# A change to a kernel

A Trainium2 kernel in raw Bass. Each change is traced through the code before it is run; then its result is given, and at the end why.

## The inputs

The reference program's inputs, by name, type and shape:

~~~text
x: float32 [12500, 64]
src: int32 [200000]
dst: int32 [200000]
edge_attr_16: float32 [200000, 16]
edge_attr_32: float32 [200000, 32]
edge_weight: float32 [200000]
L1_gnn_u: float32 [16, 1]
L1_gnn_W1: float32 [97, 128]
L1_gnn_b1: float32 [128]
L1_gnn_W2: float32 [128, 64]
L1_gnn_b2: float32 [64]
L2_gnn_W1: float32 [64, 64]
L2_gnn_b1: float32 [64]
L2_gnn_W2: float32 [64, 64]
L2_gnn_b2: float32 [64]
L3_gnn_W_node: float32 [64, 64]
L3_gnn_W_edge: float32 [16, 4]
L3_gnn_attn_src: float32 [4, 16]
L3_gnn_attn_dst: float32 [4, 16]
L3_gnn_ln_gamma: float32 [64]
L3_gnn_ln_beta: float32 [64]
~~~

## The kernel

This version passes the check below. Parts that the changes do not touch are left out, as marked.

~~~python
import concourse.bass as bass
from concourse import mybir
from contextlib import ExitStack
P = 128
N_NODES, N_EDGES, D = 12500, 200000, 64
KN = -(-N_NODES // P)
NP = KN * P
J = 16
Q = 4
NB = -(-N_EDGES // (P * 2 * J))
L = NB * 2 * J
R = 4
NBLK = 2 * NB
CHUNKS = tuple((c, min(c + P, L)) for c in range(0, L, P))
TURNS, REST = NBLK // R, NBLK % R
EP = P * L
E32, E16, HEADS, HID = 32, 16, 4, 128
HD = D // HEADS
LOW = 128
HIGH = NP // LOW
TW = D + E32 + 1
W01 = D + 2 * E32
W3 = D + HEADS
W3S = D + 2 * HEADS
HS = HD + 1
GT = 4
PARTS = ((0, 28), (28, 56), (56, 84), (84, KN))
# ... lines 28 to 33 left out
ADDED = {
    "state": 2 * NB, "stored0": 16 * NB, "stored1": 16 * NB,
# ... lines 36 to 39 left out
    "lifted": NBLK,
    "onehots": 2 * NB, "onehots_used": 2 * NB, "flag": 1, "flagrow": 1, "chain": (J - 1) * NBLK,
}
PASSES, CONVS = ("src", "c1", "c2", "at"), ("c1", "c2", "at")
ORDER = dict.fromkeys(ADDED, PASSES)
ORDER.update(dict.fromkeys((*(f"gathered{r}" for r in range(R)), "table", "table_out", "chain"),
                           CONVS))
ORDER["lifted"] = ("c1", "c2")
ORDER.update(dict.fromkeys(("onehots", "onehots_used"), ("dst", "src")))
ORDER.update(dict.fromkeys(("flag", "flagrow"), ("dst", "src")))
def upto(stage, name):
    return ORDER[name].index(stage) * ADDED[name]
# ... lines 52 to 65 left out
NORM_STEPS = ("centre", "square", "var", "scale")
# ... lines 67 to 78 left out
class Steps:
# ... lines 80 to 83 left out
    def done(self, ins):
        ins.then_inc(self.sem, 1)
# ... lines 86 to 93 left out
def program(nc, a, out):
    with ExitStack() as ctx:
        def sb(name, shape, dt=f32):
            return ctx.enter_context(nc.sbuf_tensor(name, shape, dt))
        def ps(name, shape):
            return ctx.enter_context(nc.psum_tensor(name, shape, f32))
# ... lines 100 to 104 left out
        adst_at_start = dram("adst_at_start", (EP, HEADS))
# ... lines 106 to 110 left out
        table = {"c1": dram("table_c1", (NP, D)), "c2": dram("table_c2", (NP, D)),
                 "at": dram("table_at", (NP, W3))}
        adst_table = dram("adst_table", (NP, HEADS))
        bound = {(o, w): dram(f"{w}_{o}", (HIGH, LOW)) for o in ("src", "dst") for w in ("start", "end")}
        x = sb("x", [P, KN * D])
        hrows = sb("hrows", [P, KN * W3])
# ... lines 117 to 120 left out
        digits = {(o, w): sb(f"{w}_{o}", [P, L + J], bf16) for o in ("src", "dst") for w in ("hi", "lo")}
        same_dst = sb("same_dst", [P, L])
# ... lines 123 to 132 left out
        conv_rows = hrows[:, KN * HEADS:KN * HEADS + KN * D]
        before = sb("before", [P, P])
        after = sb("after", [P, P])
# ... lines 136 to 140 left out
        nstart = {o: sb(f"nstart_{o}", [P, KN]) for o in ("src", "dst")}
        nend = {o: sb(f"nend_{o}", [P, KN]) for o in ("src", "dst")}
        has = {o: sb(f"has_{o}", [P, KN]) for o in ("src", "dst")}
        end_i = {o: sb(f"end_i_{o}", [P, KN], i32) for o in ("src", "dst")}
# ... lines 145 to 148 left out
        flagrow = {o: sb(f"flagrow_{o}", [P, P]) for o in ("src", "dst")}
# ... lines 150 to 159 left out
        first_end = {o: sb(f"first_end_{o}", [P, 1]) for o in ("src", "dst")}
        fix_from = {o: sb(f"fix_from_{o}", [P, 1], i32) for o in ("src", "dst")}
        fix_to = {o: sb(f"fix_to_{o}", [P, 1], i32) for o in ("src", "dst")}
        fix_tmp = sb("fix_tmp", [P, 2])
        fix_rows = sb("fix_rows", [P, W01])
        fix_exp = sb("fix_exp", [P, 2 * HEADS])
# ... lines 166 to 176 left out
        wedge = sb("wedge", [P, J // 2 * HEADS])
# ... lines 178 to 182 left out
        first_adst = sb("first_adst", [P, HEADS])
# ... lines 184 to 188 left out
        def carve(tensor, parts, dt=f32):
            at, got = 0, {}
            for name, size in parts:
                got[name] = tensor[:, at:at + size]
                at += size
            assert at <= tensor.shape[1], at
            return got
        cut = carve(arena_b, [("onehot", 2 * J * (LOW + HIGH) // 2), *((f"rows{r}", J * TW) for r in range(R)),
# ... lines 197 to 204 left out
        hi_in = [cut[f"hi{h}"].bitcast(bf16)[0:HIGH, :] for h in range(2)]
        early = carve(arena_a, [("zeros", J * D), ("ih", Q * HIGH // 2), ("il", Q * LOW // 2),
                                ("xs0", J * D), ("xs1", J * D), ("xb0", J * D), ("xb1", J * D),
                                ("ids0", J * P), ("ids1", J * P), ("hi_t1", J * P)])
        ranking = carve(hrows, [("snap0", J * LOW), ("snap1", J * LOW), ("hi_t0", J * P)])
# ... lines 210 to 215 left out
        hi_turned = early["hi_t1"].bitcast(bf16)[:, 0:len(CHUNKS) * P]
        zeros = early["zeros"]
        xs = [early[f"xs{h}"].rearrange("p (j f) -> p j f", f=D) for h in range(2)]
        xb = [early[f"xb{h}"].rearrange("p (j f) -> p j f", f=D) for h in range(2)]
        iota_hi = early["ih"].bitcast(bf16).rearrange("p (n t) -> p n t", t=Q)
        iota_lo = early["il"].bitcast(bf16).rearrange("p (n t) -> p n t", t=Q)
        def in_groups(table):
            return table.rearrange("p (g n) t -> p g n t", g=1).to_broadcast([P, J // Q, table.shape[1], Q])
        def spread(digit, n):
            return digit.rearrange("p (g o t) -> p g o t", o=1, t=Q).to_broadcast([P, J // Q, n, Q])
        def one(onehot, k):
            return onehot[:, k // Q, :, k % Q]
        late = carve(hrows, [(f"tb{h}", J * TW) for h in range(R)])
        tb = [late[f"tb{h}"].rearrange("p (j f) -> p j f", f=TW) for h in range(R)]
# ... lines 230 to 253 stand in the diff
                S[name] = sem(name)
            return S[name]
        mrep = chunk_max_t[:, 0:W3S]
        work = carve(arena_b, [("t0", GT * P), ("t1", GT * P), ("r0", GT * P), ("r1", GT * P),
                               ("y", PK * D), ("y1", PK * D), ("s", PK * D), ("adst", KN * HEADS), ("e", PK * HEADS)])
        block = ctx.enter_context(nc.Block())
        def by_head(rows3):
            return rows3[:, :, 0:W3].rearrange("p k (c d) -> p k c d", d=HS)
        def slots(name):
            return late[name].rearrange("p (c j) -> p c j", j=J + 1)
        def rows_of(dram_ap, w):
            return dram_ap[0:EP, :].rearrange("(p l) w -> p (l w)", p=P)
# ... lines 266 to 270 left out
        def _(sp):
            src_v = a["src"].rearrange("(p l) -> p l", p=P)
            dst_v = a["dst"].rearrange("(p l) -> p l", p=P)
# ... lines 274 to 285 left out
            sp.dma_start(rows_of(adst_at_start, HEADS).rearrange("p (n z) -> p n z", n=7),
                         bf(zeros[:, 0:L * HEADS // 7], 7)).then_inc(s("zeroed"), 16)
            for g, rows_g in states.items():
# ... lines 289 to 303 left out
            for two in range(2):
                half = slice(two * D, (two + 1) * D)
                sp.dma_start(wc["c1"][half, half], a["L2_W1"]).then_inc(wl, 16)
                sp.dma_start(wc["c2"][half, half], a["L2_W2"]).then_inc(wl, 16)
                sp.dma_start(wc["at"][half, half], a["W_node"]).then_inc(wl, 16)
                sp.dma_start(bc1[half, :], col(a["L2_b1"])).then_inc(wl, 16)
            sp.dma_start(bc2[:, :], rep(a["L2_b2"])).then_inc(wl, 16)
            sp.wait_ge(s("wedge_zero"), 1)
            for j in range(J // 2):
                sp.dma_start(wedge[j * E16:(j + 1) * E16, j * HEADS:(j + 1) * HEADS], a["W_edge"])\
# ... lines 314 to 320 left out
            for to, held in ((ids_rows, ids_turned), (hi_rows, hi_turned)):
                sp.dma_start(to[0:whole, :].rearrange("(c t) p -> t c p", t=P),
                             held[:, 0:whole].rearrange("t (c p) -> t c p", p=P)).then_inc(s("ids_out"), 16)
                sp.dma_start(to[whole:L, :], held[0:rest, whole:whole + P]).then_inc(s("ids_out"), 16)
            for n, o in enumerate(("dst", "src")):
# ... lines 326 to 343 left out
            for n in range(NBLK):
# ... lines 345 to 355 left out
            load_a32(NBLK - 1)
            for n in range(NBLK, NBLK + R):
# ... lines 358 to 366 left out
            def body(i, blocks=R, more=True):
                for h in range(blocks):
                    if more:
                        if later(i) or h >= 2:
                            sp.wait_ge(s("state"), i * R + h - 1)
# ... lines 372 to 374 left out
            def write_src(b, h):
                sp.wait_ge(s("state"), b + 1)
# ... lines 377 to 388 left out
            def write(i, h, g, w):
                sp.wait_ge(s("state"), upto(g, "state") + i * 2 + h + 1)
# ... lines 391 to 397 left out
            for g, w in (("c1", D), ("c2", D), ("at", W3S)):
                tw = W3 if g == "at" else D
                for p in range(len(PARTS)):
                    c0, c1 = columns(p)
                    sp.wait_ge(s("table"), upto(g, "table") + p + 1)
# ... lines 403 to 406 left out
                if g == "at":
                    sp.dma_start(adst_table.rearrange("(p k) w -> p (k w)", p=P), work["adst"])\
                      .then_inc(s("adst_table_out"), 16)
                    sp.wait_ge(s("adst_scattered"), 16 * KN)
                    sp.dma_start(arena_b[:, 0:L * HEADS], rows_of(adst_at_start, HEADS))\
# ... lines 412 to 415 left out
                if g == "at":
                    for n in range(3):
                        load_a16(n)
                    for n in range(NBLK):
                        write(n // 2, n % 2, g, w)
                        if n + 3 < NBLK:
# ... lines 422 to 432 left out
        def _(pool):
# ... lines 434 to 454 left out
            first_ends("dst", dst_i[:, 1:2])
            for n in range(NBLK):
# ... lines 457 to 464 left out
            def node_states(g, w, o):
                for h in range(2):
                    pool.wait_ge(s(f"stored{h}"), upto(g, f"stored{h}") + 16 * NB)
                pool.indirect_dma_start(out=fix_rows[:, 0:w], out_offset=None, in_=states[g],
                                        in_offset=AT(ap=fix_from[o][:, 0:1], axis=0)).then_inc(s("fix_in"), 16)
                pool.wait_ge(s("chunk_end"), upto(g, "chunk_end") + 1)
                pool.wait_ge(s("fixed"), upto(g, "fixed") + 1)
# ... lines 472 to 474 left out
                pool.wait_ge(s("fix_out"), upto(g, "fix_out") + 16)
# ... lines 476 to 486 left out
            for g, w in (("c1", D), ("c2", D), ("at", W3)):
                if g == "at":
                    for p in range(len(PARTS)):
                        pool.wait_ge(s("table"), upto("at", "table") + p + 1)
                        for k in range(*columns(p)):
                            pool.indirect_dma_start(out=adst_at_start, out_offset=AT(ap=start_i[:, k:k + 1], axis=0),
                                                    in_=work["adst"][:, k * HEADS:(k + 1) * HEADS], in_offset=None,
                                                    bounds_check=EP - 1, oob_is_err=False)\
                                .then_inc(s("adst_scattered"), 16)
                    pool.wait_ge(s("adst_table_out"), 16)
                    pool.indirect_dma_start(out=first_adst[:, :], out_offset=None, in_=adst_table,
                                            in_offset=AT(ap=dst_i[:, 1:2], axis=0))\
                        .then_inc(s("first_adst_in"), 16)
                pool.wait_ge(s("table_out"), upto(g, "table_out") + 16 * len(PARTS))
# ... lines 501 to 507 stand in the diff
                    for k in range(J):
                        pool.indirect_dma_start(out=gb[r][:, k * w:(k + 1) * w], out_offset=None, in_=table[g],
                                                in_offset=AT(ap=src_i[:, n * J + k:n * J + k + 1], axis=0))\
                            .then_inc(s(f"gathered{r}"), 16)
                node_states(g, W3S if g == "at" else D, "dst")
        roots = [0]
        def rstd(act, p):
            c0, c1 = columns(p)
            roots[0] += 1
            act.wait_ge(s("var"), roots[0])
            act.activation(stat2[:, c0:c1], stat2[:, c0:c1], ACT.Sqrt).then_inc(s("root"), 1)
        def turned_act(act, g, p, i):
            n, rows_in, q = turned_size(g, p, i), (3 * E32 if g == "mlp" else P), (FIRST[g, p] + i) % 2
            act.wait_ge(s("turned"), FIRST[g, p] + i + 1)
            to, got = work[f"t{q}"][0:rows_in, 0:n * P], bank[1 + q][0:rows_in, 0:n * P]
            if g == "c2":
                ins = act.activation(to, got, ACT.Relu, bias=bc1[:, 0:1])
            else:
                ins = act.activation(to, got, ACT.Copy)
            ins.then_inc(s("group_t"), 1)
        def hidden_act(act, p, i):
            n, at = groups(p)[i][1], FIRST_MLP["mlp", p] + i
            act.wait_ge(s("mlp_hid"), at + 1)
            act.activation(work[f"r{at % 2}"][:, 0:n * P], bank[3 + at % 2][:, 0:n * P], ACT.Relu, bias=b1[:, 0:1])\
# ... lines 532 to 535 left out
        def lift(act, g):
            for n in range(NBLK):
                h, r = n % 2, n % R
                act.wait_ge(s(f"gathered{r}"), upto(g, f"gathered{r}") + (n // R + 1) * (16 * J))
                if n >= 2:
                    act.wait_ge(s("state"), upto(g, "state") + n - 1)
                for m in range(2):
                    ins = act.activation(lifted_rows[h][m][:, :], gb[r][:, m * 512:(m + 1) * 512], ACT.Copy)
                ins.then_inc(s("lifted"), 1)
        def attention_act(act):
            def mask_of(n):
                act.activation(msk[n % 2][:, 0:HEADS * (J + 1)].rearrange("p (c j) -> p c j", j=J + 1)[:, :, 1:J + 1],
                               bf(same_dst[:, n * J:(n + 1) * J], HEADS), ACT.Copy).then_inc(s("at_mask"), 1)
            def edges_turned(n):
                act.wait_ge(s("edges_turned"), n + 1)
# ... lines 551 to 559 stand in the diff
                        act.wait_ge(s("at_args"), n)
                    mask_of(n + 1)
# ... lines 562 to 570 stand in the diff
            act.wait_ge(s("at_fix_args"), 1)
            act.activation(fix_exp[:, :], fix_exp[:, :], ACT.Exp).then_inc(s("at_fix_exp"), 1)
        @block.scalar
        def _(act):
            for c, (t0, t1) in enumerate(CHUNKS):
                w = t1 - t0
                act.wait_ge(s("ids_spread"), 2 * c + 1)
                act.activation(ids_turned[0:w, c * P:(c + 1) * P], bank[1 + c % 3][0:w, 0:P], ACT.Copy)\
                    .then_inc(s("ids_copied"), 1)
                act.wait_ge(s("ids_spread"), 2 * c + 2)
                act.activation(hi_turned[0:w, c * P:(c + 1) * P], bank[4 + c % 3][0:w, 0:P], ACT.Copy)\
                    .then_inc(s("ids_copied"), 1)
            act.wait_ge(s("w_loaded"), 16)
            act.activation(decay[:, :], decay[:, :], ACT.Exp, scale=-1.0).then_inc(s("decay_ready"), 1)
            def snapped(n):
                act.wait_ge(s("hist_added"), n + 1)
                for q in range(J // Q):
                    ins = act.activation(snap[n % 2][:, q * Q * LOW:(q + 1) * Q * LOW], hist4[q], ACT.Copy)
                ins.then_inc(s("snap_ready"), 1)
            def hi_t_of(n):
# ... lines 591 to 594 left out
                act.activation(hi_t[n % 2], digit, ACT.Relu, bias=ones[0:HIGH, 0:1], scale=-1.0)\
# ... lines 596 to 598 left out
            for n in range(NBLK):
                if n + 1 < NBLK:
# ... lines 601 to 604 left out
                for k in range(J):
# ... lines 606 to 608 left out
                    ins = act.activation(rows[n % R][:, k, 0:D], xb[n % 2][:, k, :], ACT.Copy, scale=decay[:, t:t + 1])
                ins.then_inc(s("scaled"), 1)
# ... lines 611 to 638 left out
        def _(pe):
            for n, o in enumerate(("dst", "src")):
                if n == 0:
                    pe.wait_ge(s("consts"), 1)
                    pe.wait_ge(s("ids_ready"), 1)
                    for c, (t0, t1) in enumerate(CHUNKS):
                        if c >= 3:
                            pe.wait_ge(s("ids_copied"), 2 * (c - 3) + 2)
                        pe.matmul(bank[1 + c % 3][0:t1 - t0, 0:P], src_f[:, t0:t1], ident[:, :], start=True, stop=True,
                                  is_transpose=True).then_inc(s("ids_spread"), 1)
                        pe.matmul(bank[4 + c % 3][0:t1 - t0, 0:P], digits["src", "hi"][:, t0:t1], ident_b[:, :],
# ... lines 650 to 653 left out
                streams = 1 if o == "dst" else J
                if o == "dst":
# ... lines 656 to 659 left out
                def body(i):
                    for h in range(2):
                        pe.wait_ge(s("onehots"), upto(o, "onehots") + i * 2 + h + 1)
                        for k in range(J):
                            last = pe.matmul(hist[k % streams], one(oh_hi[h], k), one(oh_lo[h], k), start=False, stop=False)
                        last.then_inc(s("onehots_used"), 1)
                turns(pe, body)
                if o == "dst":
                    last = pe.matmul(hist[0], zero_b[:, 0:HIGH], zero_b[:, 0:LOW], start=False, stop=True)
                else:
                    for q in range(J // Q):
                        last = pe.matmul(hist4[q], zero_b[:, 0:HIGH], bf(zero_b[:, 0:LOW], Q), start=False, stop=True)
                last.then_inc(s("hist_ready"), 1)
# ... lines 673 to 675 left out
                if o == "dst":
# ... lines 677 to 680 left out
            for q in range(J // Q):
                last = pe.matmul(hist4[q], ident[0:HIGH, 0:HIGH], bases[:, q * Q * LOW:(q + 1) * Q * LOW], start=True,
                                 stop=True)
            last.then_inc(s("hist_added"), 1)
            for n in range(NBLK):
# ... lines 686 to 688 left out
                for k in range(J):
                    last = pe.matmul(hist[k], one(oh_hi[h], k), one(oh_lo[h], k), start=False, stop=True,
                                     skip_group_check=True)
                last.then_inc(s("hist_added"), 1)
                pe.wait_ge(s("hi_t_ready"), n + 1)
                for q in range(J // Q):
                    if n:
                        pe.wait_ge(s("selected"), (n - 1) * (J // Q) + q + 1)
                    for k in range(q * Q, (q + 1) * Q):
                        at = slice(k * P, (k + 1) * P)
                        last = pe.matmul(p_cnt[q][:, k % Q * P:(k % Q + 1) * P], hi_t[h][:, at], snap[h][:, at],
                                         start=True, stop=True)
                    last.then_inc(s("counted"), 1)
            def flagrow_src():
                pe.wait_ge(s("flag"), upto("src", "flag") + 1)
                pe.matmul(p_small[:, 128:256], ones[:, :], diag[:, :], start=True, stop=True)\
                  .then_inc(s("flagrow"), 1)
            def carries(g, w):
                pe.wait_ge(s("chunk_end"), upto(g, "chunk_end") + 1)
# ... lines 708 to 714 left out
                pe.wait_ge(s("carry_t"), upto(g, "carry_t") + 1)
# ... lines 716 to 724 left out
            def turn_group(g, p, i):
# ... lines 726 to 729 left out
                for t in range(n):
                    rows_in = source(g, c0 + t * (1 if g == "mlp" else 2))
                    last = pe.matmul(bank[1 + q][0:rows_in.shape[1], t * P:(t + 1) * P], rows_in, ident[:, :],
                                     start=True, stop=True, is_transpose=True)
                last.then_inc(s("turned"), 1)
            def dense(g, p):
# ... lines 736 to 738 left out
                for i in range(len(groups(p))):
# ... lines 740 to 742 left out
                    if g == "mlp":
                        m = FIRST_MLP[g, p] + i
                        pe.matmul(bank[3 + m % 2][:, 0:n * P], w1[:, :], turned, start=True, stop=True)\
# ... lines 746 to 753 left out
                    for t in range(n):
                        w_out = w.shape[1]
                        last = pe.matmul(bank[5 + at % 2][:, t * w_out:(t + 1) * w_out], turned[:, t * P:(t + 1) * P], w[:, :],
                                         start=True, stop=True)
                    last.then_inc(s("prod"), 1)
# ... lines 759 to 769 left out
            half = J // 2 * E16
            def turn_edges(n):
# ... lines 772 to 775 left out
                for m in range(2):
                    last = pe.matmul(p_turned[h][:, m * P:(m + 1) * P], a16[h][:, m * half:(m + 1) * half], ident[:, :],
                                     start=True, stop=True, is_transpose=True)
                last.then_inc(s("edges_turned"), 1)
            pe.wait_ge(s("at_begun"), 1)
            pe.wait_ge(s("wedge_in"), 16 * (J // 2))
            for n in range(NBLK):
# ... lines 783 to 786 left out
                for m in range(2):
                    last = pe.matmul(p_score[n % 2][:, m * J // 2 * HEADS:(m + 1) * J // 2 * HEADS],
                                     a16t[n % 2][:, m * P:(m + 1) * P], wedge[:, :], start=True, stop=True)
                last.then_inc(s("edges_scored"), 1)
            carries("at", W3S)
        @block.vector
        def _(v):
            chain = [0]
            def link(ins):
                chain[0] += 1
                ins.then_inc(s("v_chain"), 1)
                v.wait_ge(s("v_chain"), chain[0])
# ... lines 799 to 819 left out
            for o, ids in (("dst", dst_i[:, 1:L + 1]), ("src", src_in)):
                link(v.tensor_scalar(t_i, ids, LOW - 1, None, ALU.bitwise_and))
                link(v.tensor_copy(digits[o, "lo"][:, 0:L], t_i))
                link(v.tensor_scalar(t_i, ids, -LOW, None, ALU.bitwise_and))
                link(v.tensor_copy(digits[o, "hi"][:, 0:L], t_i))
                for w in ("hi", "lo"):
                    link(v.memset(digits[o, w][:, L:L + J], 0.0))
# ... lines 827 to 829 left out
            link(v.tensor_tensor(same_dst[:, :], dst_i[:, 1:L + 1], dst_i[:, 0:L], ALU.is_equal))
# ... lines 831 to 848 left out
            def of_dst():
                link(v.tensor_tensor(degree[:, :], nend["dst"][:, :], nstart["dst"][:, :], ALU.subtract))
                link(v.tensor_scalar(degree[:, :], degree[:, :], 1.0, None, ALU.add))
                tell("degree_ready")
                link(v.tensor_scalar(tmpk[:, :], has["dst"][:, :], -NOWHERE, NOWHERE, ALU.mult, ALU.add))
                link(v.tensor_tensor(tmpk[:, :], tmpk[:, :], nstart["dst"][:, :], ALU.add))
# ... lines 855 to 857 left out
                link(v.tensor_tensor(flag[:, :], flag[:, :], same_dst[:, 0:1], ALU.mult))
# ... lines 859 to 861 left out
                v.wait_ge(s("flagrow"), upto("dst", "flagrow") + 1)
                link(v.tensor_copy(flagrow["dst"][:, :], p_small[:, 128:256]))
            for n, o in enumerate(("dst", "src")):
                def body(i):
                    for h in range(2):
                        if later(i):
                            v.wait_ge(s("onehots_used"), upto(o, "onehots_used") + i * 2 + h - 1)
# ... lines 869 to 871 left out
                        v.tensor_tensor(oh_hi[h], in_groups(iota_hi), spread(digits[o, "hi"][:, at], HIGH), ALU.is_equal)
                        v.tensor_tensor(oh_lo[h], in_groups(iota_lo), spread(digits[o, "lo"][:, at], LOW), ALU.is_equal)\
# ... lines 874 to 878 left out
                if o == "dst":
# ... lines 880 to 900 left out
                if o == "dst":
                    of_dst()
            def onehots_of(n):
                h, at = n % 2, slice(n * J, (n + 1) * J)
                v.tensor_tensor(oh_hi[h], in_groups(iota_hi), spread(digits["src", "hi"][:, at], HIGH), ALU.is_equal)
                v.tensor_tensor(oh_lo[h], in_groups(iota_lo), spread(digits["src", "lo"][:, at], LOW), ALU.is_equal)\
# ... lines 907 to 911 left out
            def stage_a(n, q):
                h = n % 2
                for k in range(q * Q, (q + 1) * Q):
                    t = n * J + k
                    old = xb[h][:, k - 1, :] if k else xb[1 - h][:, J - 1, :] if n else first_row[:, :]
                    if t:
                        v.wait_ge(s("v_tiles"), t)
                    v.scalar_tensor_tensor(out=xb[h][:, k, :], in0=old, scalar=same_dst[:, t:t + 1],
# ... lines 920 to 943 left out
            for n in range(NBLK + 1):
                if n < NBLK:
# ... lines 946 to 950 left out
                for q in range(J // Q):
                    if n < NBLK:
# ... lines 953 to 957 left out
                if n + 1 < NBLK:
# ... lines 959 to 961 left out
            fix_index("dst", same_dst[:, 0:1])
# ... lines 963 to 968 left out
            WS = D + E32
# ... lines 970 to 973 left out
            def caps(h, step):
                if step == 0:
# ... lines 976 to 978 left out
            for ins in same_src(0, edge_ends[:, 0:1]):
                link(ins)
            link(caps(0, 0))
            link(caps(0, 1))
            def body(i, blocks=R):
                c2.turn(i)
                for h in range(blocks):
# ... lines 986 to 989 left out
                    if later(i) or h:
                        v.wait_ge(s("state"), i * R + h)
                    for k in range(J):
                        new = st[q][:, k * W01:(k + 1) * W01]
                        if k:
                            old = st[q][:, (k - 1) * W01:k * W01]
                        elif not later(i) and h == 0:
                            old = chunk_end[:, :]
                        else:
                            old = st[1 - q][:, (J - 1) * W01:J * W01]
# ... lines 1000 to 1009 left out
                        xk = c2.done(v.scalar_tensor_tensor(out=new[:, 0:WS], in0=old[:, 0:WS],
# ... lines 1011 to 1014 left out
                        ins = v.scalar_tensor_tensor(out=new[:, WS:W01], in0=old[:, WS:W01],
                                                     scalar=cap_blk[:, q, k:k + 1],
                                                     in1=tb[h][:, k, D:WS], op0=ALU.min, op1=ALU.max)
                        if k < J - 1:
                            mk = c2.done(ins)
                        else:
                            ins.then_inc(s("state"), 1)
                assert blocks < R or c2.k == c2.per, (c2.k, c2.per)
            turns(v, body, NB * 2 // R)
            body(NB * 2 // R, 2)
            def chunk_ends(g, w):
                v.wait_ge(s("state"), upto(g, "state") + NB * 2)
# ... lines 1027 to 1035 left out
            v.wait_ge(s("flagrow"), upto("src", "flagrow") + 1)
            v.wait_ge(s("end_t"), upto("src", "end_t") + 1)
            link(v.tensor_copy(flagrow["src"][:, :], p_small[:, 128:256]))
# ... lines 1039 to 1047 left out
            v.wait_ge(s("carry"), upto("src", "carry") + 1)
# ... lines 1049 to 1069 left out
            def norm_step(step, p, y3, z3):
                c0, c1 = columns(p)
                s3 = local("s", p)
                mean, var = stat1[:, c0:c1], stat2[:, c0:c1]
                if step == "centre":
                    link(v.tensor_reduce(mean, y3, AX.X, ALU.add))
                    link(v.tensor_scalar(mean, mean, 1.0 / D, None, ALU.mult))
                elif step == "square":
                    link(v.tensor_tensor(z3, y3, bc(mean, D), ALU.subtract))
                    link(v.tensor_tensor(s3, z3, z3, ALU.mult))
                elif step == "var":
                    link(v.tensor_reduce(var, s3, AX.X, ALU.add))
# ... lines 1082 to 1088 left out
            def layer_norm(p, y3, z3):
                for step in NORM_STEPS:
                    norm_step(step, p, y3, z3)
# ... lines 1092 to 1095 left out
            link(v.tensor_tensor(tmpk[:, :], nend["src"][:, :], nstart["src"][:, :], ALU.subtract))
# ... lines 1097 to 1100 left out
            def take_group(g, p, i, to_rows):
                (c0, n), at = groups(p)[i], FIRST[g, p] + i
                v.wait_ge(s("prod"), at + 1)
                to_rows(c0, n, bank[5 + at % 2][:, 0:n * D]).then_inc(s("out_read"), 1)
# ... lines 1105 to 1121 left out
            def in_heads(c0, n, prod):
                to = hrows[:, c0 * W3:(c0 + n) * W3].rearrange("p (t c) -> p t c", c=W3)
                return v.tensor_copy(by_head(to)[:, :, :, 0:HD], prod.rearrange("p (t c d) -> p t c d", c=HEADS, d=HD))
# ... lines 1125 to 1133 left out
            def after_mlp(p, step):
                y3 = local("y1" if p % 2 else "y", p)
                if step == "centre":
                    link(v.tensor_tensor(y3, y3, part(x, p), ALU.add))
                norm_step(step, p, y3, part(x, p))
                if step == "scale":
                    tell("rows_made")
            def beside_takes(steps, g, p, to_rows):
                for i in range(max(len(steps), len(groups(p)))):
                    if i < len(steps):
                        do, p_of, step = steps[i]
                        do(p_of, step)
# ... lines 1146 to 1148 left out
            def before_mlp(p, step):
                norm_step(step, p, part(x, p), part(x, p))
            last = len(PARTS) - 1
            from_src(0)
            for p in range(len(PARTS)):
                steps = [(after_mlp, p - 1, step) for step in NORM_STEPS if p]
                steps += [(before_mlp, p, step) for step in NORM_STEPS]
                beside_takes(steps, "mlp", p, add_bias(p))
                if p < last:
                    from_src(p + 1)
                    if p:
                        take("c1", p - 1, by_dinv)
                        tell("table")
                else:
                    beside_takes([(after_mlp, p, step) for step in NORM_STEPS], "c1", p - 1, by_dinv)
# ... lines 1164 to 1217 stand in the diff
                for n in range(NBLK):
                    h = n % 2
                    if n >= 2:
                        v.wait_ge(s(f"stored{h}"), upto(g, f"stored{h}") + 16 * (n // 2))
                    if n:
                        v.wait_ge(s("state"), upto(g, "state") + n)
                    v.wait_ge(s("lifted"), upto(g, "lifted") + n + 1)
                    for k in range(J):
                        new = lifted_rows[h][k * D // 512][:, k * D % 512:k * D % 512 + D]
                        if k:
                            old = st[h][:, (k - 1) * D:k * D]
                            v.wait_ge(s("chain"), chained)
                        elif n == 0:
                            old = chunk_end[:, 0:D]
                        else:
                            old = st[1 - h][:, (J - 1) * D:J * D]
                        e = n * J + k
                        ins = v.scalar_tensor_tensor(out=st[h][:, k * D:(k + 1) * D], in0=old,
                                                     scalar=same_dst[:, e:e + 1],
                                                     in1=new, op0=ALU.mult, op1=ALU.add)
                        if k < J - 1:
                            ins.then_inc(s("chain"), 1)
                            chained += 1
                        else:
                            ins.then_inc(s("state"), 1)
                assert chained == upto(g, "chain") + ADDED["chain"]
                chunk_ends(g, D)
                tell("chunk_end")
                v.wait_ge(s("end_t"), upto(g, "end_t") + 1)
                link(v.tensor_tensor_scan(chunk_in_t[0:D, 1:P + 1], flagrow["dst"][0:D, :], p_small[0:D, 0:P], 0.0,
                                          ALU.mult, ALU.add))
                tell("carry_t")
                v.wait_ge(s("carry"), upto(g, "carry") + 1)
                link(v.tensor_copy(chunk_in[:, 0:D], p_small[:, 384:384 + D]))
                v.wait_ge(s("fix_in"), upto(g, "fix_in") + 16)
                link(v.tensor_tensor(fix_rows[:, 0:D], fix_rows[:, 0:D], chunk_in[:, 0:D], ALU.add))
                tell("fixed")
            def conv_nodes(g, p):
                nodes_in(g, p)
# ... lines 1257 to 1268 stand in the diff
                conv_nodes("c1", p)
                tell("rows_made")
                take("c2", p, by_dinv)
                tell("table")
            conv("c2")
            v.wait_ge(s("table_out"), upto("at", "table_out"))
            for p in range(len(PARTS)):
                conv_nodes("c2", p)
                xp, rows3 = part(x, p), part(conv_rows, p)
                link(v.tensor_tensor(rows3, rows3, every(bc2, p), ALU.add))
                link(v.scalar_tensor_tensor(out=xp, in0=rows3, scalar=0.0, in1=xp, op0=ALU.max, op1=ALU.add))
                layer_norm(p, xp, xp)
                tell("rows_made")
                take("at", p, in_heads)
                rows3 = part(hrows, p, W3)
                pr = local("s", p)
                pr4 = pr.rearrange("p k (c d) -> p k c d", d=HD)
                for wv, to in ((asrc_w, by_head(rows3)[:, :, :, HD]), (adst_w, part(work["adst"], p, HEADS))):
                    wv_all = wv[:, :].rearrange("p (o c d) -> p o c d", o=1, c=HEADS).to_broadcast(pr4.shape)
                    link(v.tensor_tensor(pr4, by_head(rows3)[:, :, :, 0:HD], wv_all, ALU.mult))
                    link(v.tensor_reduce(to, pr4, AX.X, ALU.add))
                tell("table")
            v.wait_ge(s("adst_in"), 16)
            v.wait_ge(s("first_adst_in"), 16)
            adst = arena_b[:, 0:L * HEADS]
            adst_h = adst.rearrange("p (l c) -> p c l", c=HEADS)
            for hd in range(HEADS):
                link(v.tensor_tensor_scan(adst_h[:, hd, :], same_dst[:, :], adst_h[:, hd, :],
                                          first_adst[:, hd:hd + 1], ALU.mult, ALU.add))
            link(v.memset(late["mx"], 0.0))
            for h in range(2):
# ... lines 1300 to 1326 stand in the diff
                    v.wait_ge(s("at_mask"), n + 1)
                    v.tensor_tensor_scan(late["fw"], msk[h][:, 0:slot_count], late["lk"], 0.0, ALU.mult, ALU.max)\
                        .then_inc(s("score"), 1)
                elif step == 5:
                    v.wait_ge(s("score"), n * 5 + 4)
                    v.tensor_tensor_scan(late["mx"][:, ::-1], msk[h][:, 1:slot_count + 1][:, ::-1],
                                         late["fw"][:, ::-1], 0.0, ALU.mult, ALU.max).then_inc(s("score"), 1)
                elif step == 6:
                    v.wait_ge(s("score"), n * 5 + 5)
# ... lines 1336 to 1363 stand in the diff
            tell("chunk_end")
            v.wait_ge(s("end_t"), upto("at", "end_t") + 2)
            fr = flagrow["dst"][0:W3S, :]
            pm, psum_t = p_small[0:W3S, 256:384], p_small[0:W3S, 0:P]
            mo = chunk_max_t[0:W3S, :]
            t1, t2 = chunk_t1[0:W3S, :], chunk_t2[0:W3S, :]
            link(v.memset(chunk_max_t[:, 0:1], 0.0))
            link(v.tensor_tensor_scan(mo[:, 1:P + 1], fr, pm, 0.0, ALU.mult, ALU.max))
            link(v.tensor_tensor(t1, fr, mo[:, 0:P], ALU.mult))
            link(v.tensor_tensor(t1, t1, mo[:, 1:P + 1], ALU.subtract))
            link(v.tensor_tensor(t2, pm, mo[:, 1:P + 1], ALU.subtract))
            tell("at_chunk_args")
# ... lines 1376 to 1380 left out
            v.wait_ge(s("carry"), upto("at", "carry") + 2)
            link(v.tensor_copy(chunk_in[:, 0:W3], p_small[:, 384:384 + W3]))
            link(v.tensor_copy(chunk_in[:, W3:W3S], p_small[:, W3:W3S]))
            v.wait_ge(s("fix_in"), upto("at", "fix_in") + 16)
            e_state, e_carry = fix_exp[:, 0:HEADS], fix_exp[:, HEADS:2 * HEADS]
            link(v.tensor_tensor(chunk_end[:, 0:HEADS], fix_rows[:, W3:W3S], chunk_in[:, W3:W3S], ALU.max))
            link(v.tensor_tensor(e_state, fix_rows[:, W3:W3S], chunk_end[:, 0:HEADS], ALU.subtract))
            link(v.tensor_tensor(e_carry, chunk_in[:, W3:W3S], chunk_end[:, 0:HEADS], ALU.subtract))
            tell("at_fix_args")
            v.wait_ge(s("at_fix_exp"), 1)
            for t, e in ((fix_rows, e_state), (chunk_in, e_carry)):
                sums = t[:, 0:W3].rearrange("p (c d) -> p c d", d=HS)
                link(v.tensor_tensor(sums, sums, bc(e, HS), ALU.mult))
            link(v.tensor_tensor(fix_rows[:, 0:W3], fix_rows[:, 0:W3], chunk_in[:, 0:W3], ALU.add))
            tell("fixed")
            for p in range(len(PARTS)):
                nodes_in("at", p)
                got, y, xp = gathered(W3S, p), local("y", p), part(x, p)
                inv = local("e", p, HEADS)
                link(v.tensor_scalar(inv, by_head(got)[:, :, :, HD], 1e-8, None, ALU.add))
                link(v.reciprocal(inv, inv))
                sums = by_head(got)[:, :, :, 0:HD]
                inv4 = inv.rearrange("p k (c o) -> p k c o", o=1).to_broadcast(sums.shape)
                link(v.tensor_tensor(sums, sums, inv4, ALU.mult))
                link(v.tensor_tensor(y.rearrange("p k (c d) -> p k c d", d=HD), sums,
                                     by_head(part(hrows, p, W3))[:, :, :, 0:HD], ALU.add))
# ... lines 1407 to 1412 left out
_NAMES = {
    "x": "x", "src": "src", "dst": "dst", "a16": "edge_attr_16", "a32": "edge_attr_32", "w": "edge_weight",
# ... lines 1415 to 1419 left out
def kernel(**inputs):
# ... lines 1421 to 1425 left out
    for short, name in _NAMES.items():
        v = np.asarray(inputs[name])
        rows_padded = {"x": NP, "src": EP, "dst": EP, "a16": EP, "a32": EP, "w": EP}.get(short)
        if rows_padded:
            full = np.full((rows_padded,) + v.shape[1:], N_NODES if short in ("src", "dst") else 0, v.dtype)
# ... lines 1431 to 1439 left out
~~~

## The check

Each version is built for the chip and then run in the instruction-level simulator with its race detector on. The run must end, and the outputs must be finite and agree with the reference within bounds. A version can fail by a data race, a semaphore race, a deadlock, NaN or inf, wrong values, a read of memory that it has not written, or a refusal by the build. The simulator fills memory that was never written with NaN and refuses most reads of bytes that still belong to an earlier tile. The race detector takes semaphore waits and drains, with what follows from them, as order. Queue order serves between TensorE's matmuls and transposes, except in the row-tile case below; on another engine it does not order a compute instruction's write after an earlier compute instruction's read, whatever the distance. It also counts as data races, when nothing orders them, two engines on one PSUM bank and 32-partition quadrant, reads included; two matmuls from different row tiles of one tiling mode into one bank and quadrant; and two Pool instructions in which different Q7 cores both read or both write the same 16 partitions, the cores being counted from each operand's start partition. A wait on an engine's compute instruction covers its earlier compute instructions. Most reads of SBUF or PSUM bytes last written under another tensor's name are refused, padding included.

## Change 1, to the kernel above

~~~diff
--- before.py
+++ after.py
@@ -230,24 +230,24 @@
         late = carve(arena_a, [("st0", J * W01), ("st1", J * W01), *((f"g{r}", J * W3) for r in range(R)),
                                ("a16_0", J * E16), ("a16_1", J * E16), ("a16t0", J * E16), ("a16t1", J * E16),
                                ("sc0", J * HEADS), ("sc1", J * HEADS), ("lk", HEADS * (J + 1)),
-                               ("fw", HEADS * (J + 1)), ("mx", HEADS * (J + 1)), ("df", HEADS * (J + 1)),
-                               ("ex", HEADS * (J + 1)), ("msk0", HEADS * (J + 1) + 1),
-                               ("msk1", HEADS * (J + 1) + 1), ("tmp", W3)])
+                               ("fw", HEADS * (J + 1)), ("df", HEADS * (J + 1)), ("tmp", W3)])
         st = [late[f"st{h}"] for h in range(2)]
         gb = [late[f"g{r}"] for r in range(R)]
-        msk = [late[f"msk{h}"] for h in range(2)]
-        run = {2 ** level: digits[o, w][:, :].bitcast(f32)[:, 0:NBLK * J // 2].rearrange("p (n k) -> p n k", k=J // 2)
-               for level, (o, w) in ((1, ("dst", "hi")), (2, ("dst", "lo")), (3, ("src", "hi")))}
         a16 = [late[f"a16_{h}"] for h in range(2)]
         a16t = [late[f"a16t{h}"] for h in range(2)]
-        bank = [ps(f"bank{n}", [P, 512]) for n in range(8)]
+        banks = ps("banks", [P, 8 * 512])
+        bank = [banks[:, n * 512:(n + 1) * 512] for n in range(8)]
         hist4 = [bank[q][0:HIGH, :] for q in range(J // Q)]
         hist = [hist4[k // Q][:, k % Q * LOW:(k % Q + 1) * LOW] for k in range(J)]
         p_cnt = [bank[J // Q + q] for q in range(J // Q)]
         p_small = bank[7]
         lifted_rows = [[bank[2 * h], bank[2 * h + 1]] for h in range(2)]
         p_turned = [bank[1 + h][:, 0:J * E16] for h in range(2)]
-        p_score = [bank[3 + h][:, 0:J * HEADS] for h in range(2)]
+        p_score = [bank[3][:, h * 256:h * 256 + J * HEADS] for h in range(2)]
+        weighed_rows = banks[:, 4 * 512:4 * 512 + J * W3].rearrange("p (j w) -> p j w", w=W3)
+        late |= carve(bank[0], [("scp0", J * HEADS), ("scp1", J * HEADS), ("sl", J * HEADS), ("mx", HEADS * (J + 1)),
+                                ("ex", HEADS * (J + 1)), ("msk0", HEADS * (J + 1) + 1), ("msk1", HEADS * (J + 1) + 1)])
+        msk = [late[f"msk{h}"] for h in range(2)]
         S = {}
         def s(name):
             if name not in S:
@@ -501,7 +501,7 @@
                 pool.wait_ge(s("src_held"), 16)
                 for n in range(NBLK):
                     if n >= R and g == "at":
-                        pool.wait_ge(s("state"), upto(g, "state") + n - R + 1)
+                        pool.wait_ge(s("weighed"), n - R + 1)
                     elif n >= R:
                         pool.wait_ge(s("lifted"), upto(g, "lifted") + n - R + 1)
                     r = n % R
@@ -551,9 +551,13 @@
                 if n >= 2:
                     act.wait_ge(s("edges_scored"), n - 1)
                 act.activation(a16t[n % 2], p_turned[n % 2], ACT.Copy).then_inc(s("edges_t"), 1)
+            def score_scaled(n):
+                act.wait_ge(s("score"), n * 5 + 2)
+                act.activation(late["sl"], late[f"sc{n % 2}"], ACT.Copy, scale=0.2).then_inc(s("scores_scaled"), 1)
             act.wait_ge(s("at_begun"), 1)
             mask_of(0)
             edges_turned(0)
+            score_scaled(0)
             for n in range(NBLK):
                 if n + 1 < NBLK:
                     if n:
@@ -562,9 +566,8 @@
                     edges_turned(n + 1)
                 act.wait_ge(s("at_args"), n + 1)
                 act.activation(late["ex"], late["df"], ACT.Exp).then_inc(s("at_exp"), 1)
-                g3 = gb[n % R].rearrange("p (j w) -> p j w", w=W3)
-                act.activation(by_head(g3)[:, :, :, HD], slots("df")[:, :, 1:J + 1].rearrange("p c j -> p j c"),
-                               ACT.Exp).then_inc(s("at_exp"), 1)
+                if n + 1 < NBLK:
+                    score_scaled(n + 1)
             act.wait_ge(s("at_chunk_args"), 1)
             act.activation(chunk_t1[0:W3S, :], chunk_t1[0:W3S, :], ACT.Exp).then_inc(s("at_chunk_exp"), 1)
             act.activation(chunk_t2[0:W3S, :], chunk_t2[0:W3S, :], ACT.Exp).then_inc(s("at_chunk_exp"), 1)
@@ -1164,54 +1167,6 @@
                     tell("table")
             take("c1", last, by_dinv)
             tell("table")
-            halves_joined = {"first": 0, "second": 0}
-            def sums_of(n, raw, carried, made, scored=None):
-                e, half = n * J, J // 2
-                def join(k, old, scalar, first):
-                    return v.scalar_tensor_tensor(out=made[:, k, :], in0=old, scalar=scalar, in1=raw[:, k, :] if first else made[:, k, :],
-                                                  op0=ALU.mult, op1=ALU.add)
-                def joined(which, ins):
-                    halves_joined[which] += 1
-                    ins.then_inc(s(f"joined_{which}"), 1)
-                def after_half(which):
-                    v.wait_ge(s(f"joined_{which}"), halves_joined[which])
-                def pairs(ks):
-                    for k in ks:
-                        last = join(k, raw[:, k - 1, :], same_dst[:, e + k:e + k + 1], True)
-                    return last
-                def level(span, ks):
-                    for k in ks:
-                        if k // span % 2:
-                            last = join(k, made[:, k // span * span - 1, :],
-                                        run[span][:, n, k // (2 * span) * span + k % span:][:, 0:1], k % span == 0)
-                    return last
-                def score(step):
-                    if scored:
-                        score_step(scored, step)
-                first, second = range(half), range(half, J)
-                joined("first", join(0, carried, same_dst[:, e:e + 1], True))
-                joined("second", pairs(range(half + 1, J, 2)))
-                pairs(range(3, half, 2))
-                score(1)
-                after_half("first")
-                joined("first", join(1, made[:, 0, :], same_dst[:, e + 1:e + 2], True))
-                after_half("second")
-                joined("second", level(2, second))
-                score(2)
-                after_half("first")
-                joined("first", level(2, first))
-                after_half("second")
-                joined("second", level(4, second))
-                score(3)
-                after_half("first")
-                joined("first", level(4, first))
-                score(4)
-                after_half("second")
-                after_half("first")
-                level(half, range(half, half + 4))
-                score(5)
-                level(half, range(half + 4, J)).then_inc(s("state"), 1)
-                score(6)
             def conv(g):
                 link(v.memset(chunk_end[:, :], 0.0))
                 chained = upto(g, "chain")
@@ -1257,12 +1212,6 @@
                 rows3 = part(conv_rows, p)
                 link(v.tensor_tensor(rows3, gathered(D, p), rows3, ALU.add))
                 link(v.tensor_tensor(rows3, rows3, per_node(dinv, p, D), ALU.mult))
-            for span, product in run.items():
-                uppers = same_dst[:, :].rearrange("p (m two k) -> p m two k", two=2, k=span)[:, :, 1, :]
-                to = product.rearrange("p n (m k) -> p (n m) k", k=span)
-                link(v.tensor_copy(to, uppers))
-                for k in range(1, span):
-                    link(v.tensor_tensor(to[:, :, k], to[:, :, k], to[:, :, k - 1], ALU.mult))
             conv("c1")
             v.wait_ge(s("table_out"), upto("c2", "table_out"))
             for p in range(len(PARTS)):
@@ -1300,27 +1249,27 @@
                 link(v.memset(msk[h], 0.0))
             tell("at_begun")
             link(v.memset(chunk_end[:, :], 0.0))
-            lk, mx, df = slots("lk"), slots("mx"), slots("df")
-            of_edges = [slots(w)[:, :, 1:J + 1].rearrange("p c j -> p j c") for w in ("lk", "mx", "ex")]
-            lk_e, mx_e, ex_e = of_edges
+            lk, mx = slots("lk"), slots("mx")
+            lk_e, mx_e, ex_e = [slots(w)[:, :, 1:J + 1].rearrange("p c j -> p j c") for w in ("lk", "mx", "ex")]
             slot_count = HEADS * (J + 1)
             def score_step(n, step):
                 h, r = n % 2, n % R
-                sc3 = late[f"sc{h}"].rearrange("p (j c) -> p j c", c=HEADS)
+                sc, scp = late[f"sc{h}"], late[f"scp{h}"]
+                sc3, scp3 = sc.rearrange("p (j c) -> p j c", c=HEADS), scp.rearrange("p (j c) -> p j c", c=HEADS)
                 g3 = gb[r].rearrange("p (j w) -> p j w", w=W3)
                 if step == 0:
                     v.wait_ge(s("edges_scored"), n + 1)
-                    v.tensor_tensor(late[f"sc{h}"], p_score[h], adst[:, n * J * HEADS:(n + 1) * J * HEADS], ALU.add)\
+                    v.tensor_tensor(scp, p_score[h], adst[:, n * J * HEADS:(n + 1) * J * HEADS], ALU.add)\
                         .then_inc(s("scores_read"), 1)
                 elif step == 1:
                     v.tensor_copy(lk[:, :, 0:1], mx[:, :, J:J + 1]).then_inc(s("score"), 1)
                 elif step == 2:
                     v.wait_ge(s("scores_read"), n + 1)
                     v.wait_ge(s(f"gathered{r}"), upto("at", f"gathered{r}") + (n // R + 1) * (16 * J))
-                    v.tensor_tensor(sc3, sc3, by_head(g3)[:, :, :, HD], ALU.add).then_inc(s("score"), 1)
+                    v.tensor_tensor(sc3, scp3, by_head(g3)[:, :, :, HD], ALU.add).then_inc(s("score"), 1)
                 elif step == 3:
-                    v.wait_ge(s("score"), n * 5 + 2)
-                    v.scalar_tensor_tensor(out=lk_e, in0=sc3, scalar=0.2, in1=sc3, op0=ALU.mult, op1=ALU.max)\
+                    v.wait_ge(s("scores_scaled"), n + 1)
+                    v.tensor_tensor(lk_e, sc3, late["sl"].rearrange("p (j c) -> p j c", c=HEADS), ALU.max)\
                         .then_inc(s("score"), 1)
                 elif step == 4:
                     v.wait_ge(s("score"), n * 5 + 3)
@@ -1336,28 +1285,43 @@
                     v.tensor_tensor(late["df"], late["lk"], late["mx"], ALU.subtract).then_inc(s("at_args"), 1)
             for step in range(7):
                 score_step(0, step)
+            chained = upto("at", "chain")
             for n in range(NBLK):
-                h, r = n % 2, n % R
+                h, r, e = n % 2, n % R, n * J
                 g3 = gb[r].rearrange("p (j w) -> p j w", w=W3)
                 s3 = st[h][:, 0:J * W3S].rearrange("p (j w) -> p j w", w=W3S)
                 ahead = n + 1 < NBLK
                 if n >= 2:
                     v.wait_ge(s(f"stored{h}"), upto("at", f"stored{h}") + 16 * (n // 2))
                 v.tensor_copy(s3[:, :, W3:W3S], mx_e)
-                v.wait_ge(s("at_exp"), n * 2 + 2)
+                v.wait_ge(s("at_exp"), n + 1)
                 carried = chunk_end[:, 0:W3] if n == 0 else st[1 - h][:, (J - 1) * W3S:(J - 1) * W3S + W3]
                 if n:
                     v.wait_ge(s("state"), upto("at", "state") + n)
                 v.tensor_tensor(late["tmp"].rearrange("p (c d) -> p c d", d=HS),
                                 carried.rearrange("p (c d) -> p c d", d=HS),
                                 slots("ex")[:, :, 0:1].to_broadcast([P, HEADS, HS]), ALU.mult)
-                hview = by_head(g3)[:, :, :, 0:HD]
-                v.tensor_tensor(hview, hview, ex_e.rearrange("p j (c o) -> p j c o", o=1)
+                v.tensor_copy(by_head(weighed_rows)[:, :, :, HD], ex_e)
+                v.tensor_tensor(by_head(weighed_rows)[:, :, :, 0:HD], by_head(g3)[:, :, :, 0:HD],
+                                ex_e.rearrange("p j (c o) -> p j c o", o=1)
                                 .to_broadcast([P, J, HEADS, HD]), ALU.mult).then_inc(s("weighed"), 1)
                 if ahead:
                     score_step(n + 1, 0)
                 v.wait_ge(s("weighed"), n + 1)
-                sums_of(n, g3, late["tmp"], s3[:, :, 0:W3], n + 1 if ahead else None)
+                for k in range(J):
+                    if k:
+                        v.wait_ge(s("chain"), chained)
+                    ins = v.scalar_tensor_tensor(out=s3[:, k, 0:W3], in0=s3[:, k - 1, 0:W3] if k else late["tmp"],
+                                                 scalar=same_dst[:, e + k:e + k + 1], in1=weighed_rows[:, k, :],
+                                                 op0=ALU.mult, op1=ALU.add)
+                    if k < J - 1:
+                        ins.then_inc(s("chain"), 1)
+                        chained += 1
+                    else:
+                        ins.then_inc(s("state"), 1)
+                    if ahead and k % 2 and k < 12:
+                        score_step(n + 1, k // 2 + 1)
+            assert chained == upto("at", "chain") + ADDED["chain"]
             chunk_ends("at", W3S)
             link(v.tensor_copy(mrep[:, 0:W3].rearrange("p (c d) -> p c d", d=HS), bc(chunk_end[:, W3:W3S], HS)))
             link(v.tensor_copy(mrep[:, W3:W3S], chunk_end[:, W3:W3S]))
~~~

### Trace

1. The diff by hunk.
- Hunk 1: `mx`, `ex`, `msk0`, `msk1` leave `arena_a`; `run` goes. Eight PSUM tensors become one, `banks` [P, 4096]. `p_score[h]` moves to bank 3, columns h*256 to h*256+64. `weighed_rows` starts at column 2048. `scp0`, `scp1`, `sl`, `mx`, `ex`, `msk0`, `msk1` are carved from bank 0.
- Hunk 2: the Pool gathers of "at" wait on `weighed` instead of `state`.
- Hunk 3: `score_scaled` on ScalarE reads `sc{h}`, writes `sl`, increments `scores_scaled`.
- Hunk 4: the second Exp goes, so `at_exp` rises by 1 per block; `score_scaled(n + 1)` is added.
- Hunks 5 and 6: `sums_of` and the filling of `run` are removed.
- Hunk 7: score step 0 writes `scp`, step 2 reads it, step 3 reads `sl` after `scores_scaled`.
- Hunk 8: `weighed_rows` is written, followed by a 16-link chain on `chain` with score steps interleaved.

2. Space. NB = ceil(200000/4096) = 49 and NBLK = 98. Bank 0 holds 64*3 + 68*2 + 69*2 = 466 of 512 columns: `scp0` 0-63, `scp1` 64-127, `sl` 128-191, `mx` 192-259, `ex` 260-327, `msk0` 328-396, `msk1` 397-465. `weighed_rows` is 16*68 = 1088 columns, 2048-3135, in banks 4, 5 and 6. `arena_a` shrinks. Both PSUM carvings fit.

3. Legality. The Trainium skill, "PSUM — Partial Sum Buffer", allows a VectorE instruction one tensor input from PSUM, and requires 4-byte writes; everything here is f32.
- Step 0: `p_score` in PSUM, `adst` in SBUF.
- Step 2: `scp3` in PSUM, `g3` in SBUF. Step 3: `sl` in PSUM, `sc3` in SBUF.
- Step 4: `msk` in PSUM, `lk` in SBUF. Step 5: `msk` in PSUM, `fw` in SBUF. Step 6: `mx` in PSUM, `lk` in SBUF.
- `tmp`: `ex` in PSUM, `carried` in SBUF. Weighing: `ex_e` in PSUM, `g3` in SBUF. Chain: `weighed_rows` in PSUM, the rest in SBUF.

Every instruction has at most one PSUM input. No Pool or DMA operand shown lies in `banks`. Only VectorE touches `weighed_rows`, so the one-bank limit of a matmul output does not arise. No refusal follows from the printed lines.

4. Counts. The chain increments `chain` for k = 0..14, 15 per block; 15*98 equals `ADDED["chain"]` = (J-1)*NBLK, and "at" is the third entry of `ORDER["chain"]`, so the assert holds. The condition `k % 2 and k < 12` gives k = 1, 3, 5, 7, 9, 11 and steps 1 to 6, in order. Steps 1 to 5 each increment `score`, five per block. `n * 5 + 2` therefore names step 2 of block n, the writer of `sc`. For n = 97, `ahead` is false and the last `score_scaled` is 97, issued in trip 96.

5. Can the waits form a cycle? ScalarE prologue: `mask_of(0)`, `edges_turned(0)`, `score_scaled(0)` (needs `score` 2). VectorE step 0 needs `edges_scored` 1, which follows `edges_turned(0)`; step 2 gives `score` 2; step 3 needs `scores_scaled` 1; step 4 needs `at_mask` 1, already given. In trip n ScalarE runs the Exp after `at_args` n+1, VectorE takes `at_exp` n+1, reaches step 2 of n+1 at k = 3, and releases `score_scaled(n + 1)`. Step 2 needs gather n+1, which needs `weighed` n-2, issued three trips earlier. The printed waits form no cycle. PE's waits at lines 772-775 and 783-786 are left out.

6. Written before read. `mx` and `msk[h]` are zeroed by linked memsets before `tell("at_begun")`, through `late["mx"]` and the new `msk`, both under the name `banks`. `sl` is written before `scores_scaled`, `ex` before `at_exp`, and `scp` before `scores_read`. `weighed_rows` gets columns HD from the copy and 0:HD from the multiply, all 68 per row; the wait on `weighed` n+1 covers both. Nothing unwritten is read.

7. Hunk 2: is `gb[r]` free at `weighed` n-R+1? Its readers for block m are step 2 and the weighing multiply. The multiply increments `weighed` to m+1, and a wait on it covers the earlier step 2. ScalarE no longer writes `g3`, and the chain reads `weighed_rows`. The gather of m+4 is ordered after both reads.

8. Bank 0, prologue: are ScalarE and VectorE kept apart? The same page of the Trainium skill states that two engines on one bank and quadrant collide even at disjoint columns, reads included. The check counts such a pair as a data race.
- ScalarE: `act.wait_ge(s("at_begun"), 1)`, then `mask_of(0)` writes `msk[0]`, bank 0 columns 328-395, all 128 partitions, and increments `at_mask`.
- VectorE step 0 writes `scp0` in bank 0 after `v.wait_ge(s("edges_scored"), 1)`. If that increment follows `edges_t` 1, from the ScalarE instruction after `mask_of(0)`, this pair is ordered; PE's wait is left out, so the pair is not counted.
- ScalarE trip 0: `if n:` skips the `at_args` wait, so `mask_of(1)` writes `msk1` (bank 0) directly after `score_scaled(0)`.
- VectorE step 3 of block 0 waits only on `scores_scaled` 1 and reads `late["sl"]`, bank 0. That increment belongs to the instruction before `mask_of(1)`, so it does not cover the mask write.
- In the other direction, ScalarE's last wait before `mask_of(1)` is `score` 2, which is step 2 and precedes step 3.

Neither access is ordered after the other. Of ScalarE's increments, step 4 waits for `at_mask` 1 only, and it reads `msk0`; step 5 writes `mx`; step 6 reads it. All four steps are unordered against `mask_of(1)` in bank 0, all four quadrants. Before the change `mx`, `msk0` and `msk1` were distinct SBUF ranges.

9. Later trips. In trip n ≥ 1, ScalarE passes `at_args` n+1 (step 6 of block n) at the top of trip n+1 and writes `msk[n % 2]` after `score_scaled(n + 1)`. VectorE step 3 of n+1 again waits only on `scores_scaled` n+2. For n+1 = 50, `mask_of(51)` meets steps 3 to 6 of block 50. A second pair: the Exp writes `ex` after `at_args` n+1, while `v.tensor_copy(s3[:, :, W3:W3S], mx_e)` reads `mx` before `v.wait_ge(s("at_exp"), n + 1)`. That copy follows step 6 and nothing holds it against the Exp, in every trip from 0 to 97.

10. Bank 3 now holds both `p_score` halves. PE's write of block n+1 follows `edges_t`, while VectorE's step 0 of block n reads the other half. The waits that decide this pair are left out.

11. Values. `sl` = 0.2*sc and max(sc, sl) is the former leaky form. The HD column is `ex_e`, the same exp(df) as the removed activation. The chain computes old*same + row, the recurrence used in `conv`. The results match in form.

12. Weighing. Steps 3 to 6 find no refusal, cycle or unwritten read in the printed lines. The missing order on bank 0 holds on every schedule, since no semaphore links the pairs. The first is `mask_of(1)` against step 3 of block 0, then the Exp against the `mx_e` copy. The forecast is a data race, a PSUM bank conflict between ScalarE and VectorE.

Verdict before the run: it fails with a data race (chance of passing: 3 in 100).

### Result

The version failed with a data race.

~~~text
PsumBankConflict: PSUM bank conflict (core 0): DVE READ(banks) and the earlier Activation WRITE(banks) both use PSUM bank 0, partitions 0-31, and nothing orders them: the earlier instruction is Activation instruction #2717 and engine DVE is only synchronized with Activation instructions through #2716.
Prior Instruction I-26691 : ACT Activation out=[dt.float32@banks_set+398:[[4096, 128], [17, 4], [1, 16]]] in=[dt.float32@same_dst_set+16:[[1568, 128], [0, 4], [1, 16]], 0, 1, 0] func=ActivationFunctionType.Copy  update:S[at_mask]++1
Current Instruction I-49954 : DVE TensorTensor wait:S[scores_scaled]>=1 out=[dt.float32@arena_a_set+9601:[[12544, 128], [1, 16], [17, 4]]] in=[dt.float32@arena_a_set+9472:[[12544, 128], [1, 64]], dt.float32@banks_set+128:[[4096, 128], [1, 64]]] op=AluOpType.max  update:S[score]++1
~~~

## Trying a fix

Step 8 found this pair: `mask_of(1)`, Activation #2717, writes `banks` at 398, while DVE's `scores_scaled` wait reaches only #2716. Step 9's `mx_e` copy against the Exp is the same slip. A repair must confine both ScalarE writes between `at_args` and `at_exp`.

~~~diff
--- before.py
+++ after.py
@@ -561,9 +561,8 @@
             for n in range(NBLK):
                 if n + 1 < NBLK:
-                    if n:
-                        act.wait_ge(s("at_args"), n)
-                    mask_of(n + 1)
                     edges_turned(n + 1)
                 act.wait_ge(s("at_args"), n + 1)
+                if n + 1 < NBLK:
+                    mask_of(n + 1)
                 act.activation(late["ex"], late["df"], ACT.Exp).then_inc(s("at_exp"), 1)
                 if n + 1 < NBLK:
@@ -1294,6 +1293,6 @@
                 if n >= 2:
                     v.wait_ge(s(f"stored{h}"), upto("at", f"stored{h}") + 16 * (n // 2))
+                v.wait_ge(s("at_exp"), n + 1)
                 v.tensor_copy(s3[:, :, W3:W3S], mx_e)
-                v.wait_ge(s("at_exp"), n + 1)
                 carried = chunk_end[:, 0:W3] if n == 0 else st[1 - h][:, (J - 1) * W3S:(J - 1) * W3S + W3]
                 if n:
~~~

After `at_args` n+1 ScalarE writes the next mask and `ex`; VectorE returns to bank 0 only after `at_exp` n+1, which covers both. `sl` is already bracketed by `score` and `scores_scaled`. No count changes, and step 4 of block n+1 needs the mask only after that Exp. The risk is bank 3: PE's left-out waits likely include `edges_t`, which follows `score_scaled(n)` and so the earlier score read. That makes a pass probable. Chance of passing: 87 in 100.

The patched version passed the check.

The run confirms that both hunks together satisfy the check (the patched version was not run on a chip); neither was tested alone. The patch cures the fault: real waits now separate the accesses. "must confine both ScalarE writes" is too strong: `msk0` and `msk1` could instead go back to `arena_a`. Given up are the next mask's overlap with steps 3 to 6 and the `mx_e` copy's with the Exp. The forecast guessed at PE's left-out waits.

## Why change 1 failed

The deciding rule is that two engines on one PSUM bank and quadrant need an order even at disjoint columns. The check applies it, and the Trainium skill, "PSUM — Partial Sum Buffer", agrees: the chip raises `PSUM_COLLISION` and colliding reads mostly return wrong data, while a write that collides only with a read, as in the reported pair, landed intact. A chip could be harmed when the two overlap in time (not run). Before the change `msk` lay in SBUF, which has no bank rule.

The trace in hindsight. Step 8 decided it and named the reported pair. Step 9's indices hold: at the top of trip n+1 the code waits on `at_args` n+1, and `mask_of(n + 2)` writes `msk[n % 2]`, so `mask_of(51)` meets block 50. Step 2's "`arena_a` shrinks" is loose: only the `late` carving of it does, and the message shows the tensor 12544 columns wide. Step 8's "columns 328-395" is loose too: that is the span of the view, and the mask write skips the first of every 17 columns, as the message shows with a start at 398 for `msk1` at 397. Step 9's second fault, the Exp against the `mx_e` copy, was not reported; the patched version orders it by moving the copy behind the `at_exp` wait. Steps 5 and 10, and the pair that step 8 set aside, rested on left-out PE waits. The patched version passed with both `p_score` halves still in bank 3, so the check found step 10's pair ordered there; the order likely runs through `score_scaled(n)` and `edges_t`.

To carry over. When a change moves buffers from SBUF into PSUM, list every TensorE, ScalarE and VectorE access per bank and 32-partition quadrant and find the waits or drains that order each cross-engine pair, since disjoint columns do not separate them. Check the instructions issued after the one whose increment is awaited, which that wait does not cover.
